# A change to a kernel

A Trainium2 kernel in raw Bass. Each change is traced through the code before it is run; then its result is given, and at the end why.

## The kernel

This version passes the check below. Parts that the changes do not touch are left out, as marked.

~~~python
from contextlib import ExitStack
import numpy as np
import concourse.bass as bass
from concourse import mybir
ALU = mybir.AluOpType
ACT = mybir.ActivationFunctionType
AX_X = mybir.AxisListType.X
F32 = mybir.dt.float32
BF16 = mybir.dt.bfloat16
U8 = mybir.dt.uint8
B, T, D = 2, 256, 128
S2 = 512
QT = T // 128
# ... lines 14 to 22 stand in the diff
KEYS = [T, S2, S2, T, S2, S2]
SA0, CA0, CA1, SA2, CA2, CA3 = range(6)
SCALE = [8 ** -0.5, 8 ** -0.5, 0.25, 1.0 / 16.0, 1.0, 8 ** -0.5]
UNITS = [(layer, b) for layer in range(6) for b in range(B)]
W_COLS = {}
# ... lines 28 to 34 left out
    _at += _w
# ... lines 36 to 42 stand in the diff
COL = {n: i for i, n in enumerate(COLS)}
# ... lines 44 to 57 left out
SLOPE_PARTS = [(h, p) for h in range(16) for p in bf16_parts(SLOPES[h])]
SLOPE_OF = [[n for n, (hh, _) in enumerate(SLOPE_PARTS) if hh == h] for h in range(16)]
ROOT2 = float(np.sqrt(np.float32(2.0)))
POWERS = [SLOPE_OF[h][0] for h in range(1, 16, 2)]
assert all(len(SLOPE_OF[h]) == 1 for h in range(1, 16, 2)) and all(b - a == POWERS[1] - POWERS[0] for a, b in zip(POWERS, POWERS[1:]))
GROUPS = [(u, g) for u, (layer, _) in enumerate(UNITS) for g in range(HEADS[layer] // 4)]
GROUP_AT = {ug: gi for gi, ug in enumerate(GROUPS)}
STEPS = [(gi, kt) for gi, (u, _) in enumerate(GROUPS) for kt in range(KEYS[UNITS[u][0]] // 128)]
STEP_AT = {s: n for n, s in enumerate(STEPS)}
RING = 3
# ... lines 68 to 87 stand in the diff
    nxt = u + 2
    query = [("qproj", nxt), ("qsplit", nxt), ("qload", nxt)]
# ... lines 90 to 105 left out
def parts(item):
    kind, layer = item[0], UNITS[GROUPS[item[1]][0]][0] if item[0] in ("scores", "shift", "finish") else None
    if kind == "scores":
        last = item[2] == len(tiles(item[1])) - 1
# ... lines 110 to 117 left out
    return {
# ... lines 119 to 131 left out
        "ctxstats": [("DVE", 2.8), ("POOL", 3.5)], "cnorm": [("POOL", 4.0)], "cT": [("PE", 0.5), ("ACT", 0.7)],
        "mod1": [("PE", 0.5), ("ACT", 0.3)], "mod2": [("PE", 0.5), ("ACT", 0.3)], "maskprep": [("DVE", 1.8)], "flag": [("PE", 0.2), ("ACT", 0.3)],
# ... lines 134 to 140 stand in the diff
    def line(items, *first):
        before = list(first)
        for item in items:
            n.setdefault(item, []).extend(before)
            before = [item]
    last_group = lambda u: GROUP_AT[(u, HEADS[UNITS[u][0]] // 4 - 1)]
    last_values = lambda u: ("values", last_step(u) - 1)
    for gi, (u, g) in enumerate(GROUPS):
        layer, b = UNITS[u]
        for i in range(len(tiles(gi))):
            line([("scores", gi, i)], ("qload", u), ("kload", u), *([("scores", gi, i - 1)] if i else [("scores", gi - 1, len(tiles(gi - 1)) - 1)] if gi else []))
        line([("shift", gi)], ("scores", gi, len(tiles(gi)) - 1), *([("shift", gi - 1)] if gi else []))
        for kt in range(KEYS[layer] // 128):
# ... lines 154 to 160 left out
        gi, kt = STEPS[s]
# ... lines 162 to 167 left out
    for u, (layer, b) in enumerate(UNITS):
# ... lines 169 to 178 left out
        for x in chain(u):
            if x[0] == "tok":
                line([x], ("norm", u, "a"))
# ... lines 182 to 190 stand in the diff
    line([("qproj", 1)], ("shift", 0))
    line([("kproj", 1)], ("shift", 0))
# ... lines 193 to 195 left out
    line([("kproj", 2)], ("inputs", 0))
    line([("ctxstats",)], ("inputs", 1))
# ... lines 198 to 218 stand in the diff
        line([("cnorm", u), ("cT", u)], ("ctxstats",))
# ... lines 220 to 247 left out
    done, free, ring, uses, out = {}, {}, [0.0] * RING, 0, []
# ... lines 249 to 255 left out
        for item, before in left.items():
# ... lines 257 to 295 left out
        _, item, marks, t = best
        kind = item[0]
        for engine, end in marks:
            free[engine] = end
        if kind in IN_RING:
# ... lines 301 to 341 left out
KSPLITS = [i[1] for i in SCHED if i[0] == "ksplit"]
# ... lines 343 to 352 left out
def build_program(nc, x_tok, x_t, ctx_tok, ctx_t, probs, mask, w, cols, rows, toks, ident, dist, slopes, tri, ones, out):
    with ExitStack() as stack:
        def sb(name, shape, dt=F32):
            return stack.enter_context(nc.sbuf_tensor(name, shape, dt))
        def sem(name):
            return stack.enter_context(nc.semaphore(name))
# ... lines 359 to 363 left out
        idb_sb = sb("idb_sb", [128, 128], BF16)
        dist_sb = sb("dist_sb", [128, 2, T], BF16)
# ... lines 366 to 372 left out
        mask_sb = sb("mask_sb", [1, B, S2], U8)
        flag_row = sb("flag_row", [1, B])
# ... lines 375 to 384 stand in the diff
        den_sb = sb("den_sb", [128, 16])
# ... lines 386 to 392 stand in the diff
        X = [sb(f"X{b}", [128, QT, D]) for b in range(B)]
        r = [sb(f"r{b}", [128, QT, D]) for b in range(B)]
        nrm = [sb(f"nrm{b}", [128, QT, D]) for b in range(B)]
        attn = [sb(f"attn{b}", [128, QT, D]) for b in range(B)]
# ... lines 397 to 403 left out
        qp = [sb(f"qp{b}", [128, PARTS, T], BF16) for b in range(B)]
        kf = sb("kf", [128, S2])
        kp = [sb(f"kp{i}", [128, PARTS, S2], BF16) for i in range(2)]
# ... lines 407 to 410 left out
        half = sb("half", [128, 8])
# ... lines 412 to 423 left out
        ring = [stack.enter_context(nc.psum_tensor(f"ring{k}", [128, 512], F32)) for k in range(RING)]
        st_ps = [stack.enter_context(nc.psum_tensor(f"st_ps{i}", [128, 1024], F32)) for i in range(2)]
        o_ps = stack.enter_context(nc.psum_tensor("o_ps", [128, 512], F32))
        scan_ps = st_ps[0][0:S_STATE, 0:512]
        z_dram = {u: nc.dram_tensor(f"z_scratch{u}", (16, T, 8), F32).ap() for u in range(12) if UNITS[u][0] in (SA2, CA2)}
        in_first = sem("in_first")
        in_ident = sem("in_ident")
        in_const = sem("in_const")
        in_ctx = sem("in_ctx")
        in_next = sem("in_next")
# ... lines 434 to 442 stand in the diff
        bank_full = [sem(f"bank_full{k}") for k in range(RING)]
        bank_free = [sem(f"bank_free{k}") for k in range(RING)]
        chain_s = [sem(f"chain{b}") for b in range(B)]
        q_parts = [sem(f"q_parts{b}") for b in range(B)]
        side_s = [sem(f"side{b}") for b in range(B)]
        dve_step = sem("dve_step")
        pool_step = sem("pool_step")
        q_landed = [sem(f"q_landed{u}") for u in range(12)]
        k_landed = [sem(f"k_landed{u}") for u in range(12)]
# ... lines 452 to 456 left out
        shift_ready = sem("shift_ready")
        shift_landed = [sem(f"shift_landed{i}") for i in range(4)]
        st_full = sem("st_full")
# ... lines 460 to 473 left out
        def W(name, k=128):
            at, n = W_COLS[name]
            return w_sb[0:k, at:at + n]
        def C(name):
            return col_sb[:, COL[name]:COL[name] + 1]
        def v_pack(u):
            layer, b = UNITS[u]
            t = (v_self if layer in (SA0, SA2) else v_even if layer in (CA0, CA2) else v_odd)[b]
# ... lines 482 to 502 stand in the diff
                e.wait_ge(bank_free[k], n)
# ... lines 504 to 511 left out
        def full(key):
            return bank_full[BANK[key][0]]
        def free(key):
            return bank_free[BANK[key][0]]
        def landings(u):
            return 16 * (TERMS + (u in ONES_AT) + (UNITS[u][0] == CA3))
        def keys_free(e, i):
            if i >= 2:
# ... lines 520 to 526 stand in the diff
                e.wait_ge(in_rest, 80)
        def chained(e, key):
            e.wait_ge(chain_s[UNITS[key[1]][1]], CHAIN[key])
# ... lines 530 to 536 stand in the diff
                taken(e, ("nT", u - 2, {CA0: "a", CA1: "c", CA2: "a", CA3: "c"}[layer]))
# ... lines 538 to 552 left out
        def _(sp):
            sp.dma_start(w_sb[:, 0:W_FIRST], w[:, 0:W_FIRST]).then_inc(in_first, 16)
            sp.dma_start(xT_in[:, :, :], x_t).then_inc(in_first, 16)
            sp.dma_start(col_sb[:, :], cols).then_inc(in_first, 16)
            for item in SCHED:
                kind = item[0]
                if item == ("inputs", 0):
                    sp.dma_start(ctxT_sb[:, :, :], ctx_t).then_inc(in_ctx, 16)
# ... lines 561 to 584 stand in the diff
                        else:
# ... lines 586 to 626 stand in the diff
                    taken(sp, ("finish", GROUP_AT[(u, 3)]))
                    for qt in range(QT):
                        sp.dma_start(z_dram[u][:, qt * 128:(qt + 1) * 128, :].rearrange("h s d -> s h d"),
                                     attn[b][:, qt, :].rearrange("p (h d) -> p h d", d=8)).then_inc(z_stored[u], 16)
                elif kind == "zload":
                    u = item[1]
                    b = UNITS[u][1]
                    sp.wait_ge(z_stored[u], 32)
# ... lines 635 to 642 left out
        def _(pe):
# ... lines 644 to 647 left out
            def turn(key, src):
                dst = claim(pe, key)
# ... lines 650 to 698 stand in the diff
                u, g = GROUPS[gi]
# ... lines 700 to 736 left out
                nc.tensor.matmul(scan_ps, W("at", S_STATE), UT[:, :, :].rearrange("p t b -> p (t b)"),
                                 start=True, stop=False, skip_group_check=True).then_inc(scan_pre, 1)
                for t in range(2, T):
                    pe.wait_ge(scan_g, t - 1)
                    nc.tensor.matmul(scan_ps[:, (t - 1) * B:t * B], W("at", S_STATE), G[:, t - 1, :], start=False,
                                     stop=(t == T - 1), skip_group_check=True).then_inc(scan_h, 1)
                    keep_clock(1)
            for item in SCHED:
# ... lines 745 to 782 left out
                elif kind == "cT":
# ... lines 784 to 787 left out
                    last.then_inc(full(item), 1)
                elif kind in ("qproj", "kproj"):
                    u = item[1]
                    layer, b = UNITS[u]
                    if kind == "qproj":
                        source_ready(pe, u)
                        src = query_source(u)
                    else:
# ... lines 796 to 802 stand in the diff
                    src = key_source(pe, u)
                    loaded(pe, layer)
# ... lines 805 to 807 left out
                    for kt in range(KEYS[layer] // 128):
                        to = dst[:, kt * 128:(kt + 1) * 128]
# ... lines 810 to 870 left out
                elif kind == "mod2":
# ... lines 872 to 877 left out
                    last.then_inc(full(item), 1)
                elif kind == "flag":
                    pe.wait_ge(mask_done, 2)
                    dst = claim(pe, item)
                    nc.tensor.matmul(dst[:, 0:B], ones_row[:, :], flag_row[:, :], start=True, stop=True).then_inc(full(item), 1)
# ... lines 883 to 892 stand in the diff
                if kind == "step":
                    n = item[1]
                    act.wait_ge(st_full, n + 1)
# ... lines 896 to 922 left out
                elif kind == "cT":
# ... lines 924 to 926 left out
                    nc.scalar.activation(cT[:, :], src[:, :], ACT.Identity, scale=C("g_x1" if layer == CA1 else "g_c"),
                                         bias=C("b_x1") if layer == CA1 else 0.0).then_inc(free(item), 1)
                elif kind == "kproj":
# ... lines 930 to 932 left out
                    src = filled(act, item)
# ... lines 934 to 944 stand in the diff
                    act.dma_start(w_sb[:, W_NEXT:W_TOTAL], w[:, W_NEXT:W_TOTAL]).then_inc(in_rest, 16)
# ... lines 946 to 948 left out
# ... lines 949 to 955 stand in the diff
                        else:
# ... lines 957 to 963 stand in the diff
                    act.wait_ge(keys_rest, KRESTS.index(u) + 1)
                    nc.scalar.activation(kp[i % 2][:, 1, 0:n], kf[:, 0:n], ACT.Copy).then_inc(keys_second, 1)
                elif kind == "vproj":
                    u = item[1]
                    layer, b = UNITS[u]
                    hd, nkt = head_dim(u), KEYS[layer] // 128
# ... lines 970 to 972 left out
# ... lines 973 to 979 stand in the diff
# ... lines 980 to 1012 left out
        def _(dve):
            steps = [0]
            def own(ins):
                steps[0] += 1
                ins.then_inc(dve_step, 1)
# ... lines 1018 to 1022 left out
            own(nc.vector.memset(den_sb[:, :], 0.0))
            after_own()
            nc.vector.memset(den_sb[:, 8:9], 1.0).then_inc(consts_set, 1)
            nc.vector.memset(q_pack[0][:, :].bitcast(F32), 0.0).then_inc(cleared["q0"], 1)
            dve.wait_ge(in_ident, 16)
            own(nc.vector.tensor_reduce(q_scale[:, :], id_sb[:, 0:128:2], AX_X, ALU.add))
            after_own()
            own(nc.vector.tensor_scalar(q_scale[:, :], q_scale[:, :], SCALE[SA0] / ROOT2 - SCALE[SA0], SCALE[SA0], ALU.mult, ALU.add))
# ... lines 1031 to 1039 left out
            for item in SCHED:
                kind = item[0]
                if kind == "scores":
                    gi, i = item[1], item[2]
                    qt, j0, n = tiles(gi)[i]
                    src = filled(dve, item)
                    nc.vector.tensor_reduce(rowmax[gi % 2][:, qt, j0:j0 + n], src[:, :].rearrange("p (h k) -> p h k", h=n), AX_X, ALU.max)\
                        .then_inc(free(item), 1)
                    if i == len(tiles(gi)) - 1:
                        for t in range(max(0, i - RING + 1), i + 1):
# ... lines 1050 to 1059 stand in the diff
                    b, hd = UNITS[u][1], head_dim(u)
                    src = filled(dve, item)[:, 0:T].rearrange("p (t j c) -> p t j c", t=QT, j=4)
                    if gi:
# ... lines 1063 to 1072 stand in the diff
                    src = filled(dve, item)
# ... lines 1074 to 1077 left out
                    to = X[b] if layer == CA1 else r[b]
                    nc.vector.tensor_tensor(to[:, :, :], src[:, 0:T].rearrange("p (t d) -> p t d", t=QT), X[b][:, :, :], ALU.add).then_inc(free(item), 1)
# ... lines 1080 to 1139 left out
                        .then_inc(chain_s[b], 1)
# ... lines 1141 to 1151 stand in the diff
                elif kind == "qsplit":
# ... lines 1153 to 1155 left out
                    at = PARTS * UNITS[u][0]
                    dve.wait_ge(q_parts[b], at + 1)
# ... lines 1158 to 1219 left out
        def _(pool):
            steps = [0]
            def own(ins):
                steps[0] += 1
                ins.then_inc(pool_step, 1)
                pool.wait_ge(pool_step, steps[0])
            own(nc.gpsimd.memset(half[:, :], -0.5))
            for item in SCHED:
# ... lines 1228 to 1234 stand in the diff
                    u = item[1]
                    v = [v_self, v_even, v_odd][u // 2][u % 2]
                    own(nc.gpsimd.memset(v[:, :], 0.0))
# ... lines 1238 to 1246 stand in the diff
                    chained(pool, ("stats", u, tag))
                    nc.gpsimd.tensor_tensor(rs[b][:, :], ve[b][:, :], half[:, 0:QT], ALU.pow).then_inc(chain_s[b], 1)
# ... lines 1249 to 1302 left out
                elif kind == "mod1":
                    for b in range(B):
                        pool.wait_ge(values_done, last_step(2 * SA0 + b))
# ... lines 1306 to 1325 stand in the diff
    import ml_dtypes
# ... lines 1327 to 1351 left out
    cols = np.stack([col[n][turn[n[1:]]] if n[1:] in turn else col[n] for n in COLS], 1)
# ... lines 1353 to 1362 left out
    slopes = np.stack([np.eye(128) * p for _, p in SLOPE_PARTS], 1)
# ... lines 1364 to 1384 left out
~~~

## The check

Each version is built for the chip and then run in the instruction-level simulator with its race detector on. The run must end, and the outputs must be finite and agree with the reference within bounds. A version can fail by a data race, a semaphore race, a deadlock, NaN or inf, wrong values, a read of memory that it has not written, or a refusal by the build. The simulator fills memory that was never written with NaN and refuses most reads of bytes that still belong to an earlier tile.

## Change 1, to the kernel above

~~~diff
--- before.py
+++ after.py
@@ -14,9 +14,9 @@
 S_STATE, P_PROG, F_FF = 64, 64, 512
 BIG = 1e30
 PARTS = 3
-TERM_ROWS = 96
-MASK_ROW = 48
 TERMS = 6
+ROW_STEP = 8
+SHIFT_ROW, ZERO_ROW, MASK_ROW = 6, 7, 14
 Q_TERM = [0, 0, 0, 1, 1, 2]
 K_TERM = [0, 1, 2, 0, 1, 0]
 HEADS = [16, 16, 8, 16, 16, 16]
@@ -36,7 +36,7 @@
 W_TOTAL = _at
 W_FIRST = W_COLS["o0"][0]
 W_NEXT = W_COLS["w12"][0]
-ONES_AT = (0, 1, 2, 3, 4, 10)
+ONES_AT = (0, 1, 2, 3, 4, 5, 10, 11)
 COLS = ["bq0", "bk0", "bq1", "bk1", "bq2", "bk2", "bq3", "bk3", "bq4", "bk4", "g_ln1", "b_ln1", "g_ln2", "b_ln2",
         "g_x1", "b_x1", "g_x2", "b_x2", "b_in", "g_sa", "b_sa", "g_ca", "b_ca", "b_f1", "g_q", "g_c"] + \
        [f"b12_{i}" for i in range(8)]
@@ -68,20 +68,23 @@
 WARM_UP = (8, 3, 2, 1)
 def heads_of(gi):
     u, g = GROUPS[gi]
-    if UNITS[u][0] == SA0:
-        first = 8 * (g % 2) + g // 2
-        return list(range(first, first + 8, 2))
-    return list(range(4 * g, 4 * g + 4))
+    if HEADS[UNITS[u][0]] == 8:
+        return list(range(4 * g, 4 * g + 4))
+    low = [4 * (g % 2) + g // 2, 4 * (g % 2) + g // 2 + 2] if UNITS[u][0] == SA0 else [2 * g, 2 * g + 1]
+    return low + [h + 8 for h in low]
+def side(gi, j):
+    return j // 2 if HEADS[UNITS[GROUPS[gi][0]][0]] == 16 else 0
 def slots(gi):
     h = heads_of(gi)
-    return slice(h[0], h[3] + 1, h[1] - h[0])
+    n = 2 if HEADS[UNITS[GROUPS[gi][0]][0]] == 16 else 4
+    return slice(h[0], h[n - 1] + 1, h[1] - h[0])
 def exp_scale(gi):
     return ROOT2 if UNITS[GROUPS[gi][0]][0] == SA0 and heads_of(gi)[0] % 2 == 0 else 1.0
 def last_step(u):
     return max(n for n, (gi, _) in enumerate(STEPS) if GROUPS[gi][0] == u) + 1
 def tiles(gi):
     n = S2 // KEYS[UNITS[GROUPS[gi][0]][0]]
-    return [(qt, j, n) for qt in range(QT) for j in range(0, 4, n)]
+    return [(qt, j, n) for qt in range(QT) for j in ((0, 2, 1, 3) if n == 1 else (0, 2))]
 def chain(u):
     layer = UNITS[u][0]
     norm = lambda tag: [("stats", u, tag), ("pow", u, tag), ("norm", u, tag)]
@@ -134,7 +137,7 @@
         "zstore": [("SP", 1.0), ("DMA", 4.0)], "zload": [("SP", 0.5), ("DMA", 2.5)], "zadd": [("DVE", 0.5)],
         "outmul": [("DVE", 0.5)], "outstore": [("SP", 0.1)],
         "scan": [("PE", 165.0)],
-        "inputs": [("ACT", 2.6)] if item == ("inputs", 1) else [("SP", 2.2)], "warm": [("PE", 0.2)], "clear": [("POOL", 1.9)], "vclear": [("POOL", 0.8)], "kclear": [("POOL", 3.6)],
+        "inputs": [("ACT", 2.6)] if item == ("inputs", 1) else [("SP", 2.2)], "warm": [("PE", 0.2)], "qzero": [("SP", 0.6), ("DMA", 2.0)], "clear": [("POOL", 0.9)], "vclear": [("POOL", 0.8)], "kclear": [("POOL", 1.8)],
     }[kind]
 def needs():
     n = {}
@@ -182,9 +185,9 @@
                 line([("ffout", u)] if layer in (CA0, CA2) else [("zadd" if layer == SA2 else "oproj", u + 2)], x)
     for u in (0, 1):
         line([("qproj", u), ("qsplit", u), ("qload", u)])
-    line([("clear", "k0"), ("clear", "q1"), ("clear", "k1"), ("vclear", 0), ("vclear", 1), ("kclear", 0), ("vclear", 2),
-          ("kclear", 1), ("vclear", 3), ("vclear", 4), ("vclear", 5), ("clear", "late")])
-    for item, what in ((("kload", 0), "k0"), (("qload", 1), "q1"), (("kload", 1), "k1"), (("kload", 4), "late")):
+    line([("clear", "k0"), ("clear", "q1"), ("clear", "k1"), ("vclear", 0), ("vclear", 1), ("kclear", 2), ("vclear", 2),
+          ("kclear", 3), ("vclear", 3), ("kclear", 4), ("vclear", 4), ("kclear", 5), ("vclear", 5)])
+    for item, what in ((("kload", 0), "k0"), (("qload", 1), "q1"), (("kload", 1), "k1")):
         line([item], ("clear", what))
     line([("inputs", 0)], ("qload", 0))
     line([("inputs", 1)], ("kload", 0))
@@ -198,21 +201,22 @@
     line([("glu", 2, 0)], ("inputs", 1))
     for u in range(6):
         line([("vproj", u)], ("vclear", u))
-    for b in range(B):
-        line([("kload", 2 + b)], ("kclear", b))
+    for u in range(2, 6):
+        line([("kload", u)], ("kclear", u))
+    for u in range(2, 12):
+        line([("qzero", u), ("scores", GROUP_AT[(u, 0)], 0)], ("step", last_step(u - 2) - 1))
     order = [0, 1, 2, 3, 4, 5, 8, 9, 6, 7, 10, 11]
     source = {6: [("xT", 0)], 7: [("xT", 1)], 4: [("cT", 4)], 5: [("cT", 5)], 10: [("cT", 10)], 11: [("cT", 11)]}
     for i, u in enumerate(order):
         line([("kproj", u), *([] if UNITS[u][0] in (SA0, SA2) else [("krest", u)]), ("ksplit", u), ("kload", u)], *source.get(u, []), *([("ksplit", order[i - 1])] if i else []))
         line([("vproj", u)], *source.get(u, []))
-    line([("kload", 5)], last_values(0))
     for b in range(B):
         line([("kload", 2 * CA2 + b)], last_values(2 * CA0 + b))
         line([("vproj", 2 * SA2 + b)], ("mod1",))
         line([("vproj", 2 * CA2 + b)], last_values(2 * CA0 + b))
         line([("vproj", 2 * CA3 + b)], ("flag",))
     line([("kload", 10)], ("maskprep",))
-    line([("kload", 11)], ("maskprep",), last_values(7))
+    line([("kload", 11)], ("maskprep",))
     contexts = [4, 5, 10, 11]
     line([("ctxstats",)], ("kproj", 1))
     for i, u in enumerate(contexts):
@@ -375,10 +379,12 @@
         flag = sb("flag", [128, B])
         pmean = sb("pmean", [P_PROG, B])
         modrow = sb("modrow", [1, B, 128])
-        q_pack = [sb(f"q_pack{b}", [128, 16 * T], BF16) for b in range(B)]
-        k_even = [sb(f"k_even{b}", [128, 16 * S2], BF16) for b in range(B)]
-        k_odd = [sb(f"k_odd{b}", [128, 16 * S2], BF16) for b in range(B)]
-        slope_sb = k_odd[0][:, 8 * S2:8 * S2 + len(POWERS) * 128].rearrange("p (n c) -> p n c", c=128)
+        q_pack = [sb(f"q_pack{b}", [128, 8 * T], BF16) for b in range(B)]
+        k_self = [sb(f"k_self{b}", [128, 8 * T], BF16) for b in range(B)]
+        k_even = [sb(f"k_even{b}", [128, 8 * S2], BF16) for b in range(B)]
+        k_odd = [sb(f"k_odd{b}", [128, 8 * S2], BF16) for b in range(B)]
+        slope_sb = sb("slope_sb", [128, len(POWERS), 128], BF16)
+        turn_sb = sb("turn_sb", [128, 10])
         v_self = [sb(f"v_self{b}", [128, 2 * 16 * 16]) for b in range(B)]
         v_even = [sb(f"v_even{b}", [128, 4 * 16 * 16]) for b in range(B)]
         v_odd = [sb(f"v_odd{b}", [128, 4 * 16 * 16]) for b in range(B)]
@@ -386,7 +392,7 @@
         probs_e = [sb(f"probs_e{i}", [128, 4 * T]) for i in range(3)]
         probs_m = [sb(f"probs_m{i}", [128, 4, 128]) for i in range(2)]
         rowmax = [sb(f"rowmax{i}", [128, QT, 4]) for i in range(2)]
-        shift_p = [sb(f"shift_p{i}", [128, QT, 2, 4], BF16) for i in range(2)]
+        shift_p = [sb(f"shift_p{i}", [128, QT, 8], BF16) for i in range(2)]
         shift_t = [sb(f"shift_t{i}", [8, T], BF16) for i in range(4)]
         o_sb = [sb(f"o_sb{i}", [128, T]) for i in range(2)]
         rden = sb("rden", [128, QT, 4, 1])
@@ -434,9 +440,9 @@
         in_rest = sem("in_rest")
         consts_set = sem("consts_set")
         half_set = sem("half_set")
-        cleared = {what: sem(f"cleared_{what}") for what in ("q0", "k0", "q1", "k1", "late")}
+        cleared = {what: sem(f"cleared_{what}") for what in ("q0", "k0", "q1", "k1")}
         k_parts = [sem(f"k_parts{b}") for b in range(B)]
-        keys_cleared = sem("keys_cleared")
+        keys_cleared = {u: sem(f"keys_cleared{u}") for u in range(2, 6)}
         values_cleared = sem("values_cleared")
         late_cleared = sem("late_cleared")
         ones_cleared = sem("ones_cleared")
@@ -482,21 +488,30 @@
             return t[:, :].rearrange("p (t h c) -> p t h c", h=HEADS[layer], c=16 if HEADS[layer] == 16 else 32)
         def k_rows(u, first, end):
             layer, b = UNITS[u]
-            if layer in (SA0, SA2):
-                return k_odd[1][first:end, b * 16 * T:(b + 1) * 16 * T]
-            return (k_odd if layer in (CA1, CA3) else k_even)[b][first:end, :]
+            return (k_self if layer in (SA0, SA2) else k_odd if layer in (CA1, CA3) else k_even)[b][first:end, :]
         def q_rows(u, first, end):
             return q_pack[UNITS[u][1]][first:end, :]
         def head_dim(u):
             return D // HEADS[UNITS[u][0]]
-        def q_term(u, n):
-            return q_pack[UNITS[u][1]][n:TERMS * head_dim(u):TERMS, :]
-        def k_term(u, n):
+        def every(t, first, step):
+            return t[first:128:step, :]
+        def k_pack(u):
             layer, b = UNITS[u]
-            end = TERMS * head_dim(u)
-            if layer in (SA0, SA2):
-                return k_odd[1][n:end:TERMS, b * 16 * T:(b + 1) * 16 * T]
-            return (k_odd if layer in (CA1, CA3) else k_even)[b][n:end:TERMS, :]
+            return (k_self if layer in (SA0, SA2) else k_odd if layer in (CA1, CA3) else k_even)[b]
+        def bias_of(name, layer):
+            return 0.0 if layer == CA3 else C(f"{name}{layer}") if layer == CA1 else turn_sb[:, COL[f"{name}{layer}"]:COL[f"{name}{layer}"] + 1]
+        def turned(name, layer):
+            m = W(f"{name}{layer}")
+            return m if layer == CA1 else m.rearrange("p (d s l) -> p s d l", s=2, l=8)
+        def shift_rows(u):
+            return q_pack[UNITS[u][1]][SHIFT_ROW:128 if UNITS[u][0] != CA1 else 64:32, :]
+        def ones_rows(u):
+            return k_pack(u)[SHIFT_ROW:128 if UNITS[u][0] != CA1 else 64:32, :]
+        def ones_from(u):
+            n = 4 if UNITS[u][0] != CA1 else 2
+            return ones.rearrange("a (b c) -> (a b) c", c=8 * S2)[0:n, 0:8 * KEYS[UNITS[u][0]]]
+        def q_landings(u):
+            return 16 * (TERMS + (u >= 2) + (UNITS[u][0] == SA2))
         def claim(e, key):
             k, n = BANK[key]
             if n:
@@ -520,7 +535,7 @@
                 e.wait_ge(k_landed[KSPLITS[i - 2]], landings(KSPLITS[i - 2]))
         def loaded(e, layer):
             if layer == SA0:
-                e.wait_ge(in_first, 64)
+                e.wait_ge(in_first, 96)
             elif layer == CA0:
                 e.wait_ge(in_next, 64)
             else:
@@ -530,7 +545,7 @@
         def source_ready(e, u):
             layer, b = UNITS[u]
             if layer == SA0:
-                e.wait_ge(in_first, 64)
+                e.wait_ge(in_first, 96)
             elif layer == SA2:
                 taken(e, ("xT", b))
             else:
@@ -561,24 +576,25 @@
                     sp.dma_start(w_sb[:, W_FIRST:W_NEXT], w[:, W_FIRST:W_NEXT]).then_inc(in_next, 16)
                     for b in range(B):
                         sp.dma_start(X[b][:, :, :], x_tok[b]).then_inc(in_next, 16)
+                elif kind == "qzero":
+                    u = item[1]
+                    b = UNITS[u][1]
+                    sp.wait_ge(st_full, last_step(u - 2))
+                    sp.dma_start(every(q_pack[b], SHIFT_ROW, 32), every(q_pack[b], ZERO_ROW, 32)).then_inc(q_landed[u], 16)
                 elif kind == "qload":
                     u = item[1]
                     layer, b = UNITS[u]
-                    hd = head_dim(u)
                     if layer == SA0:
                         sp.wait_ge(cleared[f"q{b}"], 1)
-                    if layer == SA2:
-                        sp.wait_ge(late_cleared, 2)
                     for n in range(TERMS):
                         if n == 0 or Q_TERM[n] != Q_TERM[n - 1]:
                             sp.wait_ge(q_parts[b], PARTS * layer + Q_TERM[n] + 1)
-                        sp.dma_start(q_term(u, n)[:, 0:HEADS[layer] * T].rearrange("p (h t) -> p h t", t=T),
-                                     qp[b][:, Q_TERM[n], :]).then_inc(q_landed[u], 16)
+                        sp.dma_start(every(q_pack[b], n, ROW_STEP).rearrange("p (l t) -> p l t", t=T), qp[b][:, Q_TERM[n], :]).then_inc(q_landed[u], 16)
                     if layer == SA2:
-                        sp.dma_start(q_rows(u, MASK_ROW, MASK_ROW + 1), ones[0:1, 0:16 * T]).then_inc(q_landed[u], 16)
+                        sp.dma_start(every(q_pack[b], MASK_ROW, 64), ones[:, 0:8 * T]).then_inc(q_landed[u], 16)
                 elif item == ("kload", 1):
                     sp.wait_ge(cleared["k1"], 1)
-                    sp.dma_start(k_rows(1, TERM_ROWS, TERM_ROWS + 2), ones[:, 0:16 * T]).then_inc(k_landed[1], 16)
+                    sp.dma_start(ones_rows(1), ones_from(1)).then_inc(k_landed[1], 16)
                     for part in range(PARTS):
                         if part < 2:
                             sp.wait_ge(k_parts[1], part + 1)
@@ -586,41 +602,31 @@
                             sp.wait_ge(keys_split, KSPLITS.index(1) + 1)
                         for n in range(TERMS):
                             if K_TERM[n] == part:
-                                sp.dma_start(k_term(1, n).rearrange("p (h t) -> p h t", t=T), kp[KSPLITS.index(1) % 2][:, part, 0:T]).then_inc(k_landed[1], 16)
+                                sp.dma_start(every(k_self[1], n, ROW_STEP).rearrange("p (l t) -> p l t", t=T), kp[KSPLITS.index(1) % 2][:, part, 0:T]).then_inc(k_landed[1], 16)
                 elif kind == "kload" and item != ("kload", 0):
                     u = item[1]
                     layer, b = UNITS[u]
-                    hd, n_keys = head_dim(u), KEYS[layer]
+                    n_keys = KEYS[layer]
                     sp.wait_ge(keys_split, KSPLITS.index(u) + 1)
-                    if u == 4:
-                        sp.wait_ge(cleared["late"], 1)
-                    if layer == CA1 and b == 1:
-                        sp.wait_ge(st_full, last_step(2 * SA0))
-                    if layer == CA0:
-                        sp.wait_ge(keys_cleared, b + 1)
-                    if layer == SA2:
-                        sp.wait_ge(late_cleared, 2)
-                    if layer == CA2:
-                        sp.wait_ge(st_full, last_step(2 * CA0 + b))
+                    if layer in (CA0, CA1):
+                        sp.wait_ge(keys_cleared[u], 1)
+                    if layer in (CA2, CA3):
+                        sp.wait_ge(st_full, last_step(2 * (CA0 if layer == CA2 else CA1) + b))
                     if layer == CA3:
-                        sp.wait_ge(late_cleared, 4)
                         sp.wait_ge(mask_done, 2)
-                        if b == 1:
-                            sp.wait_ge(st_full, last_step(2 * SA2 + 1))
                     for n in range(TERMS):
-                        sp.dma_start(k_term(u, n)[:, 0:HEADS[layer] * n_keys].rearrange("p (h t) -> p h t", t=n_keys),
+                        sp.dma_start(every(k_pack(u), n, ROW_STEP).rearrange("p (l t) -> p l t", t=n_keys),
                                      kp[KSPLITS.index(u) % 2][:, K_TERM[n], 0:n_keys]).then_inc(k_landed[u], 16)
                     if u in ONES_AT:
-                        sp.dma_start(k_rows(u, TERM_ROWS, TERM_ROWS + 2)[:, 0:HEADS[layer] * n_keys], ones[:, 0:HEADS[layer] * n_keys]).then_inc(k_landed[u], 16)
+                        sp.dma_start(ones_rows(u), ones_from(u)).then_inc(k_landed[u], 16)
                     if layer == CA3:
-                        sp.dma_start(k_rows(u, MASK_ROW, MASK_ROW + 1).rearrange("p (h t) -> p h t", t=n_keys),
+                        sp.dma_start(every(k_pack(u), MASK_ROW, 64).rearrange("p (l t) -> p l t", t=n_keys),
                                      mrow[:, b, :].unsqueeze(1).broadcast_to([1, 16, n_keys])).then_inc(k_landed[u], 16)
                 elif kind == "shift":
                     gi = item[1]
                     u, g = GROUPS[gi]
-                    at = TERM_ROWS
                     taken(sp, item)
-                    sp.dma_start(q_rows(u, at, at + 2).rearrange("p (h t) -> p h t", t=T)[:, slots(gi), :], shift_t[gi % 4][:, :]).then_inc(shift_landed[gi % 4], 16)
+                    sp.dma_start(shift_rows(u).rearrange("p (l t) -> p l t", t=T)[:, slots(gi), :], shift_t[gi % 4][:, :]).then_inc(shift_landed[gi % 4], 16)
                 elif kind == "zstore":
                     u = item[1]
                     b = UNITS[u][1]
@@ -650,49 +656,55 @@
                 for qt in range(QT):
                     last = nc.tensor.transpose(dst[:, qt * 128:(qt + 1) * 128], src[:, qt, :], id_sb[:, :])
                 last.then_inc(full(key), 1)
+            def half_of(gi, j):
+                return (64 * side(gi, j), 64 * side(gi, j) + 64) if UNITS[GROUPS[gi][0]][0] != CA1 else (0, 128)
             def scores(gi, i):
                 u, g = GROUPS[gi]
                 layer, b = UNITS[u]
                 qt, j0, n = tiles(gi)[i]
-                rows_n, n_keys = TERM_ROWS, KEYS[layer]
+                n_keys = KEYS[layer]
                 if g == 0 and i == 0:
-                    pe.wait_ge(q_landed[u], 16 * (TERMS + (layer == SA2)))
+                    pe.wait_ge(q_landed[u], q_landings(u))
                     pe.wait_ge(k_landed[u], landings(u))
                     if layer == SA0:
                         pe.wait_ge(in_const, 32)
                 dst = claim(pe, ("scores", gi, i))
-                for j in range(n):
-                    h = heads_of(gi)[j0 + j]
-                    to = dst[:, j * n_keys:(j + 1) * n_keys]
-                    last = nc.tensor.matmul(to, q_rows(u, 0, rows_n)[:, h * T + qt * 128:h * T + (qt + 1) * 128],
-                                            k_rows(u, 0, rows_n)[:, h * n_keys:(h + 1) * n_keys], start=True, stop=(layer != SA0))
-                    if layer == SA0:
-                        last = nc.tensor.matmul(to, slope_sb[:, h // 2, :], dist_sb[:, qt, :], start=False, stop=True)
+                for j in range(j0, j0 + n):
+                    first, end = half_of(gi, j)
+                    l = heads_of(gi)[j] % 8
+                    last = nc.tensor.matmul(dst[:, (j - j0) * n_keys:(j - j0 + 1) * n_keys], q_rows(u, first, end)[:, l * T + qt * 128:l * T + (qt + 1) * 128],
+                                            k_rows(u, first, end)[:, l * n_keys:(l + 1) * n_keys], start=(j == j0), stop=(layer != SA0), skip_group_check=True)
+                if layer == SA0:
+                    for j in range(j0, j0 + n):
+                        last = nc.tensor.matmul(dst[:, (j - j0) * n_keys:(j - j0 + 1) * n_keys], slope_sb[:, heads_of(gi)[j] // 2, :], dist_sb[:, qt, :],
+                                                start=False, stop=True, skip_group_check=True)
                 last.then_inc(full(("scores", gi, i)), 1)
             def shift(gi):
                 dst = claim(pe, ("shift", gi))
                 pe.wait_ge(shift_ready, gi + 1)
                 for qt in range(QT):
                     last = nc.tensor.transpose(dst[0:8, qt * 64:(qt + 1) * 64].bitcast(BF16),
-                                               shift_p[gi % 2][:, qt, :, :].rearrange("p a h -> p (a h)"), idb_sb[:, :])
+                                               shift_p[gi % 2][:, qt, :], idb_sb[:, :])
                 last.then_inc(full(("shift", gi)), 1)
             def step(n):
                 gi, kt = STEPS[n]
                 u, g = GROUPS[gi]
                 layer, b = UNITS[u]
-                rows_n, n_keys = 128, KEYS[layer]
+                n_keys = KEYS[layer]
                 if kt == 0:
                     pe.wait_ge(shift_landed[gi % 4], 16 * (gi // 4 + 1))
                 if n >= 2:
                     pe.wait_ge(exp_done, n - 1)
                 dst = st_ps[n % 2]
-                for j in range(4):
-                    h = heads_of(gi)[j]
-                    to = dst[:, j * T:(j + 1) * T]
-                    last = nc.tensor.matmul(to, k_rows(u, 0, rows_n)[:, h * n_keys + kt * 128:h * n_keys + (kt + 1) * 128],
-                                            q_rows(u, 0, rows_n)[:, h * T:(h + 1) * T], start=True, stop=(layer != SA0))
-                    if layer == SA0:
-                        last = nc.tensor.matmul(to, slope_sb[:, h // 2, :], dist_sb[:, kt, :], start=False, stop=True)
+                for j in (0, 2, 1, 3):
+                    first, end = half_of(gi, j)
+                    l = heads_of(gi)[j] % 8
+                    last = nc.tensor.matmul(dst[:, j * T:(j + 1) * T], k_rows(u, first, end)[:, l * n_keys + kt * 128:l * n_keys + (kt + 1) * 128],
+                                            q_rows(u, first, end)[:, l * T:(l + 1) * T], start=(j % 2 == 0), stop=(layer != SA0), skip_group_check=True)
+                if layer == SA0:
+                    for j in range(4):
+                        last = nc.tensor.matmul(dst[:, j * T:(j + 1) * T], slope_sb[:, heads_of(gi)[j] // 2, :], dist_sb[:, kt, :],
+                                                start=False, stop=True, skip_group_check=True)
                 last.then_inc(st_full, 1)
             def values(n):
                 gi, kt = STEPS[n]
@@ -796,7 +808,7 @@
                         src = key_source(pe, u)
                     loaded(pe, layer)
                     dst = claim(pe, item)
-                    nc.tensor.matmul(dst[:, 0:src.shape[1]], W(f"{kind[0]}{layer}"), src, start=True, stop=True).then_inc(full(item), 1)
+                    nc.tensor.matmul(dst[:, 0:src.shape[1]], turned(kind[0], layer), src, start=True, stop=True).then_inc(full(item), 1)
                 elif kind == "vproj":
                     u = item[1]
                     layer = UNITS[u][0]
@@ -883,10 +895,12 @@
         @block.scalar
         def _(act):
             act.dma_start(id_sb[:, :], ident).then_inc(in_ident, 16)
+            for half in range(2):
+                act.dma_start(turn_sb[half * 64:(half + 1) * 64, :], cols[:, 0:10].rearrange("(d s l) c -> s d l c", s=2, l=8)[half]).then_inc(in_first, 16)
             act.dma_start(row_sb[:, :, :], rows).then_inc(in_first, 16)
             act.dma_start(dist_sb[:, :, :], dist).then_inc(in_const, 16)
-            act.dma_start(slope_sb, slopes[:, POWERS[0]:POWERS[-1] + 1:POWERS[1] - POWERS[0], :]).then_inc(in_const, 16)
-            act.wait_ge(in_first, 64)
+            act.dma_start(slope_sb[:, :, :], slopes[:, POWERS[0]:POWERS[-1] + 1:POWERS[1] - POWERS[0], :]).then_inc(in_const, 16)
+            act.wait_ge(in_first, 96)
             nc.scalar.activation(half_b[:, :], col_sb[:, COL["b12_0"]:COL["b12_0"] + 4], ACT.Copy, scale=0.5).then_inc(half_set, 1)
             for item in SCHED:
                 kind = item[0]
@@ -934,11 +948,11 @@
                     if i >= 1:
                         act.wait_ge(keys_split, i)
                     if layer == SA0:
-                        nc.scalar.activation(kp[i % 2][:, 0, 0:n], src[:, 0:n], ACT.Identity, bias=C("bk0")).then_inc(k_parts[UNITS[u][1]], 1)
+                        nc.scalar.activation(kp[i % 2][:, 0, 0:n], src[:, 0:n], ACT.Identity, bias=bias_of("bk", SA0)).then_inc(k_parts[UNITS[u][1]], 1)
                     elif layer != SA2:
                         keys_free(act, i)
-                        nc.scalar.activation(kp[i % 2][:, 0, 0:n], src[:, 0:n], ACT.Identity, bias=C(f"bk{layer}") if layer != CA3 else 0.0)
-                    nc.scalar.activation(kf[:, 0:n], src[:, 0:n], ACT.Identity, bias=C(f"bk{layer}") if layer != CA3 else 0.0)\
+                        nc.scalar.activation(kp[i % 2][:, 0, 0:n], src[:, 0:n], ACT.Identity, bias=bias_of("bk", layer))
+                    nc.scalar.activation(kf[:, 0:n], src[:, 0:n], ACT.Identity, bias=bias_of("bk", layer))\
                         .then_inc(free(item), 1)
                 elif item == ("inputs", 1):
                     act.dma_start(tok_sb[:, :, :], toks).then_inc(in_next, 16)
@@ -949,7 +963,7 @@
                     act.dma_start(tri_sb[:, :], tri).then_inc(in_rest, 16)
                 elif item == ("kload", 0):
                     act.wait_ge(cleared["k0"], 1)
-                    act.dma_start(k_rows(0, TERM_ROWS, TERM_ROWS + 2), ones[:, 0:16 * T]).then_inc(k_landed[0], 16)
+                    act.dma_start(ones_rows(0), ones_from(0)).then_inc(k_landed[0], 16)
                     for part in range(PARTS):
                         if part < 2:
                             act.wait_ge(k_parts[0], part + 1)
@@ -957,7 +971,7 @@
                             act.wait_ge(keys_split, KSPLITS.index(0) + 1)
                         for n in range(TERMS):
                             if K_TERM[n] == part:
-                                act.dma_start(k_term(0, n).rearrange("p (h t) -> p h t", t=T), kp[KSPLITS.index(0) % 2][:, part, 0:T]).then_inc(k_landed[0], 16)
+                                act.dma_start(every(k_self[0], n, ROW_STEP).rearrange("p (l t) -> p l t", t=T), kp[KSPLITS.index(0) % 2][:, part, 0:T]).then_inc(k_landed[0], 16)
                 elif kind == "krest":
                     u = item[1]
                     n, i = KEYS[UNITS[u][0]], KSPLITS.index(u)
@@ -973,7 +987,7 @@
                     if layer >= SA2:
                         act.wait_ge(values_done, last_step({SA2: 2 * SA0, CA2: 2 * CA0, CA3: 2 * CA1}[layer] + b))
                     if layer == CA3:
-                        act.wait_ge(late_cleared, 4)
+                        act.wait_ge(late_cleared, 1)
                         taken(act, ("flag",))
                     nc.scalar.activation(v_pack(u)[:, :, :, 0:hd], src[:, 0:nkt * 128].rearrange("p (t h d) -> p t h d", t=nkt, d=hd),
                                          ACT.Copy, scale=flag[:, b:b + 1] if layer == CA3 else 1.0).then_inc(free(item), 1)
@@ -1050,10 +1064,12 @@
                             taken(dve, ("scores", gi, t))
                         if gi >= 2:
                             filled(dve, ("shift", gi - 2))
-                        own(nc.vector.tensor_scalar(shift_p[gi % 2][:, :, 0, :], rowmax[gi % 2][:, :, :], -1.0, None, ALU.mult))
+                        n = 2 if HEADS[UNITS[GROUPS[gi][0]][0]] == 16 else 1
+                        p = shift_p[gi % 2][:, :, :].rearrange("p t (s a i) -> p a t s i", s=n, a=2)
+                        m = rowmax[gi % 2][:, :, :].rearrange("p t (s i) -> p t s i", s=n)
+                        own(nc.vector.tensor_scalar(p[:, 0], m, -1.0, None, ALU.mult))
                         after_own()
-                        nc.vector.scalar_tensor_tensor(shift_p[gi % 2][:, :, 1, :], rowmax[gi % 2][:, :, :], -1.0,
-                                                       shift_p[gi % 2][:, :, 0, :], ALU.mult, ALU.subtract).then_inc(shift_ready, 1)
+                        nc.vector.scalar_tensor_tensor(p[:, 1], m, -1.0, p[:, 0], ALU.mult, ALU.subtract).then_inc(shift_ready, 1)
                 elif kind == "finish":
                     gi = item[1]
                     u, g = GROUPS[gi]
@@ -1063,10 +1079,11 @@
                         taken(dve, ("finish", gi - 1))
                     own(nc.vector.reciprocal(rden[:, :, :, :], src[:, :, :, hd:hd + 1]))
                     after_own()
+                    n = 2 if HEADS[UNITS[u][0]] == 16 else 1
                     for qt in range(QT):
-                        last = nc.vector.tensor_tensor(attn[b][:, qt, :].rearrange("p (h d) -> p h d", d=hd)[:, slots(gi), :],
-                                                       src[:, qt, :, 0:hd], rden[:, qt, :, :].broadcast_to([128, 4, hd]), ALU.mult)
-                    last.then_inc(free(item), 1)
+                        last = nc.vector.tensor_tensor(attn[b][:, qt, :].rearrange("p (s l d) -> p s l d", s=n, d=hd)[:, :, slots(gi), :],
+                                                       src[:, qt, :, 0:hd].rearrange("p (s i) d -> p s i d", s=n),
+                                                       rden[:, qt, :, :].rearrange("p (s i) o -> p s i o", s=n).broadcast_to([128, n, 4 // n, hd]), ALU.mult)
                 elif kind in ("oproj", "ffout"):
                     u = item[1]
                     layer, b = UNITS[u]
@@ -1141,11 +1158,11 @@
                 elif kind == "qproj":
                     u = item[1]
                     layer, b = UNITS[u]
-                    dve.wait_ge(in_first, 64)
+                    dve.wait_ge(in_first, 96)
                     if u >= 2:
-                        dve.wait_ge(q_landed[u - 2], 16 * (TERMS + (UNITS[u - 2][0] == SA2)))
+                        dve.wait_ge(q_landed[u - 2], q_landings(u - 2))
                     src = filled(dve, item)
-                    bias = C(f"bq{layer}") if layer != CA3 else 0.0
+                    bias = bias_of("bq", layer)
                     scale = q_scale[:, :] if layer == SA0 else SCALE[layer]
                     nc.vector.tensor_scalar(qp[b][:, 0, :], src[:, 0:T], bias, scale, ALU.add, ALU.mult).then_inc(q_parts[b], 1)
                     nc.vector.tensor_scalar(qf[b][:, :], src[:, 0:T], bias, scale, ALU.add, ALU.mult).then_inc(free(item), 1)
@@ -1228,7 +1245,7 @@
                 kind = item[0]
                 if kind == "clear":
                     what = item[1]
-                    to = {"late": k_odd[0][96:128, 0:8 * S2], "q1": q_pack[1][:, :], "k0": k_odd[1][:, 0:16 * T], "k1": k_odd[1][:, 16 * T:32 * T]}[what]
+                    to = {"q1": q_pack[1], "k0": k_self[0], "k1": k_self[1]}[what][:, :]
                     nc.gpsimd.memset(to.bitcast(F32), 0.0).then_inc(cleared[what], 1)
                     pool.wait_ge(cleared[what], 1)
                 elif kind == "vclear":
@@ -1238,9 +1255,9 @@
                     nc.gpsimd.memset(v_pack(u)[:, :, :, head_dim(u):head_dim(u) + 1], 1.0).then_inc(values_cleared, 1)
                     pool.wait_ge(values_cleared, u + 1)
                 elif kind == "kclear":
-                    b = item[1]
-                    nc.gpsimd.memset(k_even[b][:, :].bitcast(F32), 0.0).then_inc(keys_cleared, 1)
-                    pool.wait_ge(keys_cleared, b + 1)
+                    u = item[1]
+                    nc.gpsimd.memset(k_pack(u)[:, :].bitcast(F32), 0.0).then_inc(keys_cleared[u], 1)
+                    pool.wait_ge(keys_cleared[u], 1)
                 elif kind == "pow":
                     u, tag = item[1], item[2]
                     b = UNITS[u][1]
@@ -1306,20 +1323,14 @@
                         nc.gpsimd.memset(v_self[b][:, :].rearrange("p (t h c) -> p t h c", h=16, c=16)[:, :, :, 8:9], 0.0).then_inc(ones_cleared, 1)
                         pool.wait_ge(ones_cleared, b + 1)
                 elif kind == "scan":
-                    pool.wait_ge(st_full, last_step(2 * CA1 + 1))
-                    for b in range(B):
-                        own(nc.gpsimd.memset(q_pack[b][32:64, :].bitcast(F32), 0.0))
-                        own(nc.gpsimd.memset(q_pack[b][64:96, :].bitcast(F32), 0.0))
-                    own(nc.gpsimd.memset(k_odd[1][32:64, :].bitcast(F32), 0.0))
-                    nc.gpsimd.memset(k_odd[1][64:96, :].bitcast(F32), 0.0).then_inc(late_cleared, 2)
-                    pool.wait_ge(late_cleared, 2)
                     pool.wait_ge(values_done, last_step(2 * CA1 + 1))
                     for b in range(B):
                         own(nc.gpsimd.memset(v_odd[b][:, :], 0.0))
-                        own(nc.gpsimd.memset(v_odd[b][:, :].rearrange("p (t h c) -> p t h c", h=16, c=16)[:, :, :, 8:9], 1.0))
-                    own(nc.gpsimd.memset(k_odd[0][32:64, :].bitcast(F32), 0.0))
-                    nc.gpsimd.memset(k_odd[0][64:128, :].bitcast(F32), 0.0).then_inc(late_cleared, 2)
-                    pool.wait_ge(late_cleared, 4)
+                        last = nc.gpsimd.memset(v_odd[b][:, :].rearrange("p (t h c) -> p t h c", h=16, c=16)[:, :, :, 8:9], 1.0)
+                        if b == 0:
+                            own(last)
+                    last.then_inc(late_cleared, 1)
+                    pool.wait_ge(late_cleared, 1)
 GLUS = [i for i in SCHED if i[0] == "glu"]
 MASKED_AT = {n: i for i, n in enumerate(it[1] for it in SCHED if it[0] == "triangle")}
 def kernel(**inputs):
~~~

### Trace

1. The hunks, in diff order:
   - Constants: `ROW_STEP = 8`, `SHIFT_ROW, ZERO_ROW, MASK_ROW = 6, 7, 14`; `ONES_AT` gains 5 and 11.
   - `heads_of`, `side`, `slots`, `tiles`: head order within a group and score tile order.
   - Cost table and `needs`: `qzero` added, clears renamed, edges moved.
   - Buffers: `q_pack` halves, `k_self` is new, `k_even`/`k_odd` halve, `slope_sb` and `turn_sb` get their own space, `shift_p` changes shape.
   - Semaphores: `cleared` loses "late"; `keys_cleared` becomes one per unit.
   - Views: `every`, `k_pack`, `bias_of`, `turned`, `shift_rows`, `ones_rows`, `ones_from`, `q_landings`.
   - `in_first` waits go from 64 to 96.
   - SP: `qzero`, `qload`, `kload`, `shift` DMAs.
   - PE: `scores`, `shift`, `step`, projections.
   - ACT: `turn_sb` loads, biases, ones rows.
   - DVE: packing of `shift_p`, then `finish`, then `qproj`.
   - Pool: clears and the tail of `scan`.

2. Head layout. Row `n + 8*k` of a pack, with k from 0 to 15, receives source partitions 8k to 8k+7 through `every(q_pack[b], n, ROW_STEP).rearrange("p (l t) -> p l t", t=T)`. The source order is (s, d, l), because `turned` views the weight columns as "p (d s l) -> p s d l". Head h = 8s + l therefore occupies rows 64s to 64s+63 and slot l. `heads_of` gives `low + [h + 8 for h in low]`, and `l = heads_of(gi)[j] % 8` with `side = j // 2` picks the same place. For SA0, group 0 is [0, 2, 8, 10] and `slots` is slice(0, 3, 2): two slots. These agree.

3. Does the new `turn_sb` arrive before it is read? ACT issues two halves, each [64, 10] from an 8 x 8 x 10 view, plus `row_sb`: 48 on `in_first`. SP adds `w_sb`, `xT_in` and `col_sb`: 48. The total is 96, which is what `loaded`, `source_ready`, ACT and the DVE `qproj` now wait for. The full count closes it. COL indices 0 to 9 are the bq/bk names, so the ten columns suffice.

4. Space. `q_pack` was 8192 bytes each and is now 4096; `k_even` and `k_odd` go from 16384 each to 8192; `k_self` adds 2 x 4096 and `slope_sb` 2048. The sum falls, and no limit is in sight.

5. Score accumulation. With n = 2, the tile's two heads share one 2 KiB ring bank: `start=(j == j0)` clears the bits once, and the second head writes 256 disjoint columns whose bits are clear, so it overwrites. The Trainium skill's PSUM page describes this as one of the working idioms for two groups in one bank. The slope products with `start=False` then add. In `step`, j = 0 and 1 occupy bank 0 of `st_ps`, j = 2 and 3 bank 1; the order 0, 2, 1, 3 with `start=(j % 2 == 0)` starts each bank once, before its second head.

6. Could two row tiles write one bank at once? In `step`, side 0 (j = 0, 1) goes to bank 0 and side 1 (j = 2, 3) to bank 1. In `scores`, tiles of n = 2 hold heads of one side. Separate banks close that for the half-height products of `step`; in `scores` a ring bank can take either side in turn, and `claim`'s wait on `bank_free` orders the two. The slope products that follow use all 128 rows; matmuls complete in program order as the skill states, but whether a 64-row product overlaps a 128-row one is not spelled out there. This remains a small doubt.

7. Shift rows. `shift_rows(u)` is rows 6, 38, 70, 102 (two of them for CA1). `shift_t` has 8 rows, ordered (s a i) by the DVE packing `"p t (s a i) -> p a t s i"`. The destination order is s, a, slot i: 4 x 2 x T. Sizes and order match. CA1 gives n = 1, a = 2, i = 4, with rows 6 and 38: 2 x 4 x T, also matched.

8. `qzero` copies the zero rows 7, 39, 71, 103 over the shift rows after `st_full >= last_step(u - 2)`, when the previous unit's transposed scores have finished. `q_landings` counts it: 16 * (6 + 1) for u >= 2, plus one for SA2. The count matches the DMAs issued.

9. DVE `finish`, old against new. The old block ended with
   `last.then_inc(free(item), 1)`
   after the loop over qt. The new block assigns `last = nc.vector.tensor_tensor(...)` inside the loop, and the next printed line is `elif kind in ("oproj", "ffout"):`. Is the increment somewhere else? The hunk's header, `-1063,10 +1079,11`, settles it: three context lines, five new lines and three context lines make 11, so no line lies hidden between. The preceding `own(...)` on the reciprocal raises `dve_step` only. The release is gone.

10. Who needs it? `free(key)` returns `bank_free[BANK[key][0]]`, and `src = filled(dve, item)` shows that `finish` reads a ring bank. Use number n of bank k is claimed with `e.wait_ge(bank_free[k], n)` under `if n:`. Take finish of group 0 as use m of bank k: after it, `bank_free[k]` holds m instead of m + 1. The next claimant of bank k on PE waits for m + 1. The only later increments of that semaphore come from consumers of later uses of the same bank, and those need that claim first. Nothing can raise it. PE's queue stops there, with many scores, shifts and projections still to come over only `RING = 3` banks.

11. Are there other waiters? DVE at the next finish runs `taken(dve, ("finish", gi - 1))` under `if gi:`; SP at `zstore` runs `taken(sp, ("finish", ...))`. The body of `taken` is left out, but step 10 needs only the printed claim. Both fronts depend on the increment that no instruction makes.

12. The remaining places, briefly. `late_cleared` now reaches 1, once, from the last `v_odd` memset, and ACT waits for 1. `keys_cleared[u]` has a key for u = 2 to 5, exactly the units of CA0 and CA1 that wait. The mask DMA for CA3 sends a [1, 16, n_keys] broadcast into a [2, 8, n_keys] view; the element counts agree, and how the builder balances the shapes is not printed. `ones_from` reshapes 2 x 8192 into 4 x 4096, in bounds.

13. Weighing. The missing release in `finish` is met on every schedule, as soon as the bank that held the first finish is claimed again. The doubts in steps 6 and 12 are only possibilities, and a builder refusal over DMA shapes is the only one that would come earlier. The forecast is that PE waits for ever on `bank_free` of that bank, with DVE and the DMA queues stalled behind it: a deadlock.

Verdict before the run: it deadlocks (chance of passing: 2 in 100).

### Result

The version was refused by the build.

~~~text
AssertionError: matmul: the stationary operand (lhsT) lowers to [[5120, 128], [8, 2], [16, 8], [1, 8]], which must be a [K, M] pattern with exactly one free dimension (got 4 dims including the partition dim); slice or rearrange lhsT so its free dims merge (the compiler back end: "RHS AP can only have one free dimension")
  line 1393, in kernel: build_program(nc, *args, out)
  line 648, in build_program: @block.tensor
  line 811, in _: nc.tensor.matmul(dst[:, 0:src.shape[1]], turned(kind[0], layer), src, start=True, stop=True).then_inc(full(item), 1)
~~~

## Trying a fix

The message rejects the stationary operand of the projection matmul. `turned` views 128 weight columns as "p (d s l) -> p s d l", lowered to free dimensions [8, 2], [16, 8], [1, 8]: s steps 8, d steps 16, l steps 1. These cannot merge, while `lhsT` permits one free dimension. [5120, 128] is the partition dimension. Step 2 checked this ordering but not its legality. The change set it off by replacing `W(...)` with `turned(...)`. A repair must put (s, d, l) contiguously in SBUF before the matmul. A DMA from `w` can do so per side with three dimensions, leaving the unprinted host packing alone. CA1 already uses plain `W`. Step 9's missing release in `finish` is a separate fault and is restored too.

~~~diff
--- before.py
+++ after.py
@@ -386,4 +386,6 @@
         slope_sb = sb("slope_sb", [128, len(POWERS), 128], BF16)
         turn_sb = sb("turn_sb", [128, 10])
+        turn_w = sb("turn_w", [128, 12, 128], w.dtype)
+        in_turn = {layer: sem(f"in_turn{layer}") for layer in (SA0, CA0, SA2, CA2, CA3)}
         v_self = [sb(f"v_self{b}", [128, 2 * 16 * 16]) for b in range(B)]
         v_even = [sb(f"v_even{b}", [128, 4 * 16 * 16]) for b in range(B)]
@@ -502,6 +504,11 @@
             return 0.0 if layer == CA3 else C(f"{name}{layer}") if layer == CA1 else turn_sb[:, COL[f"{name}{layer}"]:COL[f"{name}{layer}"] + 1]
         def turned(name, layer):
-            m = W(f"{name}{layer}")
-            return m if layer == CA1 else m.rearrange("p (d s l) -> p s d l", s=2, l=8)
+            return W(f"{name}{layer}") if layer == CA1 else turn_w[:, 2 * layer + (1 if name == "k" else 0), :]
+        def load_turned(e, layer):
+            for i, name in enumerate("qk"):
+                at, n = W_COLS[f"{name}{layer}"]
+                for s in range(2):
+                    e.dma_start(turn_w[:, 2 * layer + i, s * 64:(s + 1) * 64].rearrange("p (d l) -> p d l", l=8),
+                                w[:, at:at + n].rearrange("p (d s l) -> p s d l", s=2, l=8)[:, s, :, :]).then_inc(in_turn[layer], 16)
         def shift_rows(u):
             return q_pack[UNITS[u][1]][SHIFT_ROW:128 if UNITS[u][0] != CA1 else 64:32, :]
@@ -570,4 +577,5 @@
             sp.dma_start(xT_in[:, :, :], x_t).then_inc(in_first, 16)
             sp.dma_start(col_sb[:, :], cols).then_inc(in_first, 16)
+            load_turned(sp, SA0)
             for item in SCHED:
                 kind = item[0]
@@ -577,4 +585,6 @@
                     for b in range(B):
                         sp.dma_start(X[b][:, :, :], x_tok[b]).then_inc(in_next, 16)
+                    for layer in (CA0, SA2, CA2, CA3):
+                        load_turned(sp, layer)
                 elif kind == "qzero":
                     u = item[1]
@@ -809,4 +819,6 @@
                     loaded(pe, layer)
                     dst = claim(pe, item)
+                    if layer != CA1:
+                        pe.wait_ge(in_turn[layer], 64)
                     nc.tensor.matmul(dst[:, 0:src.shape[1]], turned(kind[0], layer), src, start=True, stop=True).then_inc(full(item), 1)
                 elif kind == "vproj":
@@ -1085,4 +1097,5 @@
                                                        src[:, qt, :, 0:hd].rearrange("p (s i) d -> p s i d", s=n),
                                                        rden[:, qt, :, :].rearrange("p (s i) o -> p s i o", s=n).broadcast_to([128, n, 4 // n, hd]), ALU.mult)
+                    last.then_inc(free(item), 1)
                 elif kind in ("oproj", "ffout"):
                     u = item[1]
~~~

Each projection now receives a contiguous 128-column `lhsT`. Two matrices times two sides make four DMAs, 64 on that layer's own semaphore, which PE awaits in full. `turn_w` takes 6144 bytes per partition, less than the packs released. The restored increment lets the ring continue after `finish`. The risks are the unprinted host column order, the DMA view shapes, and an ACT or DVE refusal in blocks that the first build never reached. Chance of passing: 66 in 100.

The patched version passed the check.

The pass confirms that the build accepts the contiguous `lhsT` and that results agree; the patched version was not run on a chip. It cures the fault and keeps the change's layout. It costs 20 more DMAs and, at 4 bytes an element (the dtype of `w` is not printed), 6144 bytes per partition, and it reads those weight columns from `w` a second time. `loaded(pe, layer)` still waits for the plain weights as well. The release in `finish` was not tested alone. The word "must" in the try is too strong: plain `W(...)`, with the (s, d, l) order made by the later `qload` and `kload` DMAs, would also give `lhsT` one free dimension.

## Why change 1 failed

The stationary operand may have one free dimension; the rule comes from the build's message. Two neighbouring dims of count above 1 merge only where the outer step equals the inner step times the inner count. For d over l that product is 8, and for s over d it is 128, so neither pair merges. Before the change, `W(...)` handed over a plain slice of neighbouring columns, as CA1 still does.

On a chip. The build refuses this version, so no program exists and nothing reaches a chip.

The trace in hindsight. Step 2 used "p (d s l) -> p s d l" only to check which head lands in which row. That a matmul accepts such a view as `lhsT` was assumed. Writing out its steps and counts from the printed line would have shown that nothing merges.

Step 13 was false in holding that a refusal over DMA shapes was the only thing that could come earlier: a matmul operand was refused while the program was still being built.

Step 9 miscounted the hunk: it has four new lines and seven context lines, with `for qt in range(QT):` among the context, though the total of 11 holds. Its finding stands in the code: `last.then_inc(free(item), 1)` was dropped from `finish`. The patched version puts it back. The deadlock of step 10 was not run; it remains likely from the printed `claim`, though the lines that fill `BANK` are left out.

To carry over. When a change hands a matmul a rearranged view as lhsT, write out its [step, count] pairs and check that the free dims merge into one, before following any run-time hazard.
